# A change to a kernel

A Trainium2 kernel in raw Bass. Each change is traced through the code before it is run; then its result is given, and at the end why.

## The inputs

From the reference program:

~~~python
kernel_name = 'mk_gnn_preln_d2_gnn_r8_5d20ee'
~~~

The reference program's inputs, by name, type and shape:

~~~text
x: float32 [6250, 48]
src: int32 [200000]
dst: int32 [200000]
edge_attr_40: float32 [200000, 40]
edge_weight: float32 [200000]
node_type_119: int32 [6250]
node_vec: float32 [6250]
L0_gnn_Wq: float32 [4, 48, 48]
L0_gnn_gq: float32 [4, 48]
L0_gnn_bq: float32 [4, 48]
L0_gnn_Wk: float32 [4, 48, 48]
L0_gnn_gk: float32 [4, 48]
L0_gnn_bk: float32 [4, 48]
L0_gnn_Wm: float32 [4, 48, 48]
L0_gnn_Wu: float32 [4, 96, 48]
L0_gnn_go: float32 [4, 48]
L0_gnn_bo: float32 [4, 48]
L0_gnn_F1W: float32 [40, 48]
L0_gnn_F1b: float32 [48]
L0_gnn_F2W: float32 [48, 48]
L0_gnn_F2b: float32 [48]
L0_gnn_gn: float32 [48]
L0_gnn_bn: float32 [48]
L0_gnn_emb: float32 [119, 32]
L0_gnn_adapt: float32 [32, 32]
~~~

## The kernel

This version passes the check below. Parts that the changes do not touch are left out, as marked.

~~~python
from contextlib import ExitStack
import concourse.bass as bass
from concourse import mybir
F32, BF16, FP8, I32 = mybir.dt.float32, mybir.dt.bfloat16, mybir.dt.float8e4, mybir.dt.int32
ALU, ACT, AX = mybir.AluOpType, mybir.ActivationFunctionType, mybir.AxisListType
ds = bass.ds
N, E, H, RBF, L, G, NELEM = 6250, 200000, 48, 40, 4, 32, 119
CUT, KSTEP, ALPHA = 6.0, 5, 0.8
P = 128
NB = -(-N // P)
TAIL = N - (NB - 1) * P
NPAD = NB * P
CAP = P
EP = 125
ET = E // EP
NS = 8
SC = ET // NS
JB = 10
CELLS = NB * NB
GRID = CELLS * P
NOV = E // P
F_SRC, F_DST, F_W, F_BS, F_BD, RW = 40, 41, 42, 43, 44, 45
GC = 7
NG = NB // GC
KW = H + 1
DW = 2 * H + 1
GW = H + 1 + G
BIG = 1e30
HALF_PI = 1.5707963267948966
ENGINES = ("sync", "tensor", "vector", "scalar", "gpsimd")
def build(nc, x, src, dst, edge_attr_40, edge_weight, node_type_119, node_vec, Wq, gq, bq, Wk, gk, bk, Wm, Wu, go,
          bo, F1W, F1b, F2W, F2b, gn, bn, emb, adapt, out, debug=None):
    REC = nc.dram_tensor("edge_records", (GRID + NOV * P, RW), F32)
    OHD = nc.dram_tensor("one_hots", (NB, NG, P, 3 * GC * P // 4), F32)
    ADJ = nc.dram_tensor("adjacency", (NB, P, NB * P), BF16)
    rec_rows = REC[0:GRID, :].rearrange("(b p c) w -> b p (c w)", p=P, c=NB)
    rec_extra = REC[GRID:GRID + NOV * P, :].rearrange("(j p) w -> j p w", p=P)
    adj_groups = ADJ[:, :, :].rearrange("b s e -> s b e")
    ctx = ExitStack()
    with ctx:
        def sem(name):
            return ctx.enter_context(nc.semaphore(name))
        order, turn, absorb = sem("order"), sem("turn"), sem("absorb")
        s_load, s_edges, s_pe, s_dve, s_rank, s_idx = (sem(n) for n in
            ("prep_load", "edge_loads", "prep_pe", "prep_dve", "rank_done", "slots_done"))
        s_asm = sem("records_assembled")
        s_scat = [sem(f"records_scattered_{k}") for k in range(10)]
        s_hpe, s_hdve = sem("hist_pe"), sem("hist_dve")
        s_aload = [sem(f"adj_loaded_{k}") for k in range(2)]
        s_apes, s_afold = sem("adj_multiplied"), sem("adj_folded")
        def scope():
            return ExitStack()
        def sb(stack, name, shape, dt=F32):
            return stack.enter_context(nc.sbuf_tensor(name, shape, dt))
        X = sb(ctx, "X", [P, NB, H])
        HN = sb(ctx, "HN", [P, NB, H])
        ACC = sb(ctx, "ACC", [P, NB, KW])
        SMAX = sb(ctx, "SMAX", [P, NB])
        DEG = sb(ctx, "DEG", [P, NB])
        MULT = sb(ctx, "MULT", [P, NB])
        LOGM = sb(ctx, "LOGM", [P, NB])
        STAT = sb(ctx, "STAT", [P, 4, NB])
        iota_f = sb(ctx, "iota_f", [P, P])
        iota_i = sb(ctx, "iota_i", [P, P], I32)
        part_f = sb(ctx, "part_f", [P, 1])
        part_i = sb(ctx, "part_i", [P, 1], I32)
        ident = sb(ctx, "ident", [P, P])
        ident8 = sb(ctx, "ident8", [P, P], FP8)
        ones8 = sb(ctx, "ones8", [P, 1], FP8)
        ones_row = sb(ctx, "ones_row", [1, P])
        half_pi = sb(ctx, "half_pi", [P, 1])
        zero1 = sb(ctx, "zero1", [P, 1])
        LP = sb(ctx, "LP", [P, 6, L, H])
        GN = sb(ctx, "GN", [P, 2, H])
        WQK = sb(ctx, "WQK", [H, L, 2 * H])
        WM = sb(ctx, "WM", [H, L, H])
        WU = sb(ctx, "WU", [H, L, 2, H])
        F1 = sb(ctx, "F1", [RBF, H])
        F1B = sb(ctx, "F1B", [H, 1])
        F2 = sb(ctx, "F2", [H, H])
        F2B = sb(ctx, "F2B", [1, H])
        n_extra = sb(ctx, "n_extra", [1, 1], I32)
        psum = ctx.enter_context(nc.psum_tensor("psum", [P, 8 * 512], F32))
        def bank(b, n=1):
            return psum[:, b * 512:(b + n) * 512]
        with scope() as st:
            src_i, dst_i = sb(st, "src_i", [EP, ET], I32), sb(st, "dst_i", [EP, ET], I32)
            tmp_i = sb(st, "tmp_i", [EP, ET], I32)
# ... lines 89 to 108 left out
            rec_out = sb(st, "rec_out", [EP, 2, NS, 5, RW])
            zeros = sb(st, "zeros", [P, NB * RW])
        ze_tab = sb(ctx, "ze_tab", [P, NB, 2 * G])
        with scope() as st:
            z_row = sb(st, "z_row", [NELEM, NPAD], I32)
            z_hot = sb(st, "z_hot", [NELEM, NPAD])
            EMB = sb(st, "EMB", [NELEM, 2 * G])
            embT = sb(st, "embT", [G, NELEM])
            adapt_sb = sb(st, "adapt_sb", [G, G])
        with scope() as st:
            TD = sb(st, "TD", [P, 3, NB, DW], BF16)
            TS = sb(st, "TS", [P, 3, NB, KW], BF16)
            with scope() as s2:
                HT = sb(s2, "HT", [H, NPAD])
                AT = sb(s2, "AT", [H, NPAD])
                W1 = sb(s2, "W1", [P, NB, DW])
                W2 = sb(s2, "W2", [P, NB, DW])
            with scope() as s2:
                rec = sb(s2, "rec", [P, GC, RW])
                td_row = sb(s2, "td_row", [P, 3, DW], BF16)
                ts_row = sb(s2, "ts_row", [P, 3, KW], BF16)
                oh = sb(s2, "oh", [P, NG, 3, GC, P], FP8)
                oh_d = sb(s2, "oh_d", [P, GC, P], FP8)
                os32 = sb(s2, "os32", [P, GC, P])
                adj_out = sb(s2, "adj_out", [P, GC, P], BF16)
                attrT = sb(s2, "attrT", [RBF, GC * P])
                act1 = sb(s2, "act1", [H, GC * P])
                src_e = sb(s2, "src_e", [P, GC, G])
                gate = sb(s2, "gate", [P, GC, H])
                cw = sb(s2, "cw", [P, 3, GC])
                val = sb(s2, "val", [P, GC, KW])
                xk = sb(s2, "xk", [P, GC, KW])
                runmax = sb(s2, "runmax", [P, P])
                rowmax = sb(s2, "rowmax", [P, 4])
                smax3 = sb(s2, "smax3", [P, 3], BF16)
                S = sb(s2, "S", [P, NB])
                ES = sb(s2, "ES", [P, 2, NB])
                HE = sb(s2, "HE", [P, NB, H])
                VAL = sb(s2, "VAL", [P, NB, KW])
        with scope() as st:
            AJ = sb(st, "AJ", [P, 2, NB, 4 * P], BF16)
            dinv = sb(st, "dinv", [P, NB])
            g_f = sb(st, "g_f", [P, NB, H])
            g_r = sb(st, "g_r", [P, NB, H])
            g3 = sb(st, "g3", [P, NB, 3, H], BF16)
            mm = sb(st, "mm", [P, NB, H])
            rec_l = sb(st, "rec_l", [P, RW])
            ohs_l, ohd_l, ohsT_l = (sb(st, n, [P, P]) for n in ("ohs_l", "ohd_l", "ohsT_l"))
            val_l = sb(st, "val_l", [P, H])
        block = ctx.enter_context(nc.Block())
        def program(name, e):
            count = [0]
            def serial(steps, wait_last=False):
                for who, fn, inc in steps:
                    if who == name:
                        e.wait_ge(order, count[0])
                        fn(e).then_inc(order, inc)
                    count[0] += inc
            def barrier():
                for who in ENGINES:
                    if who == name:
                        e.wait_ge(order, count[0])
                        e.drain().then_inc(order, 1)
                    count[0] += 1
                e.wait_ge(order, count[0])
            turns = e.alloc_register("turns_" + name)
            e.reg_mov(turns, 1)
            if name == "sync":
                e.sem_inc(turn, 1)
            def in_turn(steps):
                off = 0
                for who, fn, inc in steps:
                    if who == name:
                        e.wait_ge(turn, e.snap(turns, min_val=1, max_val=1 << 29) + off)
                        e.sem_inc(absorb, 1)
                        fn(e).then_inc(turn, inc)
                    off += inc
                e.reg_add(turns, turns, off)
            def in_turn_end():
                e.wait_ge(turn, e.snap(turns, min_val=1, max_val=1 << 29))
                e.sem_inc(absorb, 1)
            def sy(fn): return ("sync", fn, 16)
            def po(fn): return ("gpsimd", fn, 1)
            def v(fn): return ("vector", fn, 1)
            def a(fn): return ("scalar", fn, 1)
            def t(fn): return ("tensor", fn, 1)
            def many(fns):
                def run(e):
                    for f in fns:
                        last = f(e)
                    return last
                return run
            def bc(ap, shape):
                return ap.broadcast_to(shape)
            def load_all():
                flat = lambda w: w.rearrange("l h -> (l h)").partition_broadcast(P)
# ... lines 205 to 214 left out
                def mult_main(e):
                    with nc.allow_non_contiguous_dma(reason="one column of node values per block"):
                        return e.dma_start(MULT[:, 0:NB - 1], node_vec[0:(NB - 1) * P].rearrange("(b p) -> p b", p=P))
# ... lines 218 to 243 left out
            def count_cells():
# ... lines 245 to 266 left out
                HG = NS
                groups = ET // HG
                iota49 = lambda n: iota_f[0:EP, 0:NB].unsqueeze(1).broadcast_to([EP, n, NB])
                if name == "vector":
                    e.tensor_scalar(iota_f[:, :], iota_f[:, :], 1.0, None, ALU.subtract).then_inc(s_hdve, 1)
                    e.wait_ge(s_hdve, 1)
                    for g in range(groups):
# ... lines 274 to 276 left out
                        e.tensor_tensor(one_bs[:, g % 2], iota49(HG), bs_f[:, c0:c0 + HG].unsqueeze(2).broadcast_to([EP, HG, NB]), ALU.is_equal)
                        e.tensor_tensor(one_bd[:, g % 2], iota49(HG), bd_f[:, c0:c0 + HG].unsqueeze(2).broadcast_to([EP, HG, NB]), ALU.is_equal).then_inc(s_hdve, 1)
                    e.wait_ge(s_hpe, groups)
                if name == "tensor":
                    for g in range(groups):
                        e.wait_ge(s_hdve, g + 2)
                        for k in range(HG):
                            c = g * HG + k
                            s, i = c // SC, c % SC
                            last = e.matmul(bank(0)[0:NB, s * NB:(s + 1) * NB], one_bs[:, g % 2, k, :], one_bd[:, g % 2, k, :],
                                            start=i == 0, stop=i == SC - 1)
                        last.then_inc(s_hpe, 1)
                tot, over, chunks, before = cell[:, 0], cell[:, 1], cell[:, 2], cell[:, 3]
                steps = [
# ... lines 291 to 312 left out
            def extra_count():
                e.wait_ge(order, count[0])
                e.sem_inc(absorb, 1)
                return e.value_load(n_extra[0:1, 0:1], min_val=0, max_val=NOV)
            def fill_extra():
                barrier()
                n = extra_count()
                with e.If(n > 0):
                    with e.Fori(0, n) as j:
                        in_turn([sy(lambda e: e.dma_start(rec_extra[ds(j, 1), :, :].rearrange("o p w -> (o p) w"), zeros[:, 0:RW]))])
                    in_turn_end()
                barrier()
            def place_edges():
                ITER = SC
# ... lines 327 to 331 left out
                def scattered(i):
                    e.wait_ge(s_scat[i % 10], 16 * NS * (i // 10 + 1))
                at4 = lambda ps, s, w, tot=4: (s // 4) * 512 + (s % 4) * w
                if name == "sync":
                    for b in range(ITER // JB):
                        if b:
                            e.wait_ge(s_asm, 2 * b)
                        e.dma_start(attr_in[:, :, :, :].rearrange("p s i r -> p s (i r)"),
                                    attr[:, :, b * JB * RBF:(b + 1) * JB * RBF]).then_inc(s_edges, 16)
                if name == "scalar":
                    for b in range(ITER // JB):
                        e.wait_ge(s_edges, 16 * (b + 1))
                        for h in range(2):
# ... lines 345 to 348 left out
                            for k in range(5):
                                j = 5 * h + k
                                e.copy(rec_out[:, n % 2, :, k, 0:RBF], attr_in[:, :, j, :])
                                last = e.copy(rec_out[:, n % 2, :, k, RBF:RW], fields_s[:, :, b * JB + j, :])
                            last.then_inc(s_asm, 1)
                if name == "tensor":
                    for i in range(ITER):
                        if i:
                            e.wait_ge(s_rank, i)
                        for s in range(NS):
# ... lines 359 to 361 left out
                            last = e.transpose(bsT[0:NB, o:o + EP], bs_f[:, col:col + 1].broadcast_to([EP, NB]), ident_e)
                        last.then_inc(s_pe, 1)
                        e.wait_ge(s_dve, 2 * i + 1)
                        for s in range(NS):
                            e.matmul(hist_ps[0:NB, s * NB:(s + 1) * NB], one_bs[:, i % 2, s, :], one_bd[:, i % 2, s, :], start=True, stop=True)
                        for s in range(NS):
                            o = at4(None, s, 2 * NB)
                            last = e.matmul(found_ps[0:EP, o:o + 2 * NB], one_bsT[:, s, :], base[:, s, :, :].rearrange("p a b -> p (a b)"), start=True, stop=True)
                        last.then_inc(s_pe, 1)
                if name == "vector":
                    iota49 = iota_f[0:EP, 0:NB].unsqueeze(1).broadcast_to([EP, NS, NB])
                    for i in range(ITER):
# ... lines 374 to 379 left out
                        for h in range(2):
                            last = e.tensor_scalar(one_bsT[:, 4 * h:4 * h + 4, :].rearrange("p s e -> p (s e)"), bsT[0:NB, h * 512:h * 512 + 4 * EP],
                                                   part_f[0:NB, 0:1], None, ALU.is_equal)
                        last.then_inc(s_dve, 1)
                        for s in range(NS):
                            o = at4(None, s, EP)
                            last = e.scalar_tensor_tensor(junk[:, s, :], keyT[0:EP, o:o + EP], key_f[:, s * SC + i:s * SC + i + 1], lower[:, :],
                                                          ALU.is_equal, ALU.mult, accum_out=rank[:, s:s + 1])
                        last.then_inc(s_rank, 1)
                        e.wait_ge(s_pe, 2 * i + 2)
                        for h in range(2):
# ... lines 391 to 394 left out
                        c = [0]
                        def link(ins):
                            c[0] += 1
                            ins.then_inc(s_load, 1)
                            e.wait_ge(s_load, 6 * i + c[0])
                        link(e.tensor_reduce(found[:, :, :], look[:, :, :, :], AX.X, ALU.add))
# ... lines 401 to 408 left out
                if name == "gpsimd":
                    for i in range(ITER):
                        e.wait_ge(s_idx, i + 1)
                        e.wait_ge(s_asm, i // 5 + 1)
                        for s in range(NS):
                            e.indirect_dma_start(REC[:, :], bass.IndirectOffsetOnAxis(ap=slot_i[:, i % 4, s:s + 1], axis=0),
                                                 rec_out[:, (i // 5) % 2, s, i % 5, :], None).then_inc(s_scat[i % 10], 16)
                    for i in range(ITER - 10, ITER):
                        scattered(i)
                barrier()
                serial([v(lambda e: e.tensor_scalar(iota_f[:, :], iota_f[:, :], 1.0, None, ALU.add))])
            def wide(ap, w=H):
                return ap.unsqueeze(2).broadcast_to([P, NB, w])
            def every(ap, w=H):
                return ap.unsqueeze(1).broadcast_to([P, NB, w])
            def normalise(to, of, tmp, g=None, b=None):
                mean, var = STAT[:, 0, :], STAT[:, 1, :]
                steps = [
# ... lines 427 to 440 left out
            def split(parts, of, rest):
                return [
                    a(lambda e: e.copy(parts[0], of)),
                    v(lambda e: e.tensor_tensor(rest, of, parts[0], ALU.subtract)),
                    a(lambda e: e.copy(parts[1], rest)),
                    v(lambda e: e.tensor_tensor(parts[2], rest, parts[1], ALU.subtract)),
                ]
            def transposed(to, of):
                steps = []
                for b0 in range(0, NB, 16):
                    n = min(16, NB - b0)
                    steps += [
                        t(many([lambda e, b0=b0, k=k: e.transpose(bank(0, 4)[0:H, k * P:(k + 1) * P], of[:, b0 + k, 0:H], ident[:, :])
                                for k in range(n)])),
                        a(lambda e, b0=b0, n=n: e.copy(to[:, b0 * P:(b0 + n) * P], bank(0, 4)[0:H, 0:n * P])),
                    ]
                return steps
# ... lines 458 to 498 left out
            def after_gate():
                tot = STAT[:, 2, :]
                serial([
                    v(lambda e: e.tensor_scalar(tot, ACC[:, :, H], 1e-8, None, ALU.max)),
                    v(lambda e: e.reciprocal(STAT[:, 3, :], tot)),
                    v(lambda e: e.tensor_tensor(W1[:, :, 0:H], ACC[:, :, 0:H], wide(STAT[:, 3, :]), ALU.mult)),
                    v(lambda e: e.tensor_tensor(W1[:, :, 0:H], W1[:, :, 0:H], HN[:, :, :], ALU.add)),
                    *normalise(HN[:, :, :], W1[:, :, 0:H], W2[:, :, 0:H], GN[:, 0, :], GN[:, 1, :]),
                ])
# ... lines 508 to 550 left out
            def one(ap):
                return ap
            def bd_of(bd, k, n=1):
                return slice(bd + k, bd + k + n) if isinstance(bd, int) else ds(bd, n)
            def build_one_hots(n, ohg):
                spots = bank(0, 2)
                where = lambda f: rec[:, 0:n, f:f + 1].broadcast_to([P, n, P])
                iotas = iota_f[:, :].unsqueeze(1).broadcast_to([P, n, P])
                flip = lambda of: t(many([lambda e, c=c: e.matmul(spots[:, c * P:(c + 1) * P], of[:, c, :], ident8[:, :], start=True, stop=True) for c in range(n)]))
                take = lambda k: a(lambda e: e.activation(ohg[:, k, 0:n, :], spots[:, 0:n * P].rearrange("p (c e) -> p c e", c=n), ACT.Copy, saturate=False))
                return [
                    v(lambda e: e.tensor_tensor(ohg[:, 2, 0:n, :], iotas, where(F_SRC), ALU.is_equal, saturate=False)),
                    v(lambda e: e.tensor_tensor(oh_d[:, 0:n, :], iotas, where(F_DST), ALU.is_equal, saturate=False)),
                    flip(ohg[:, 2, :, :]), take(0), flip(oh_d[:, :, :]), take(1),
                ]
            def gather(n, spot, hot, rows, width):
                return t(many([lambda e, c=c, k=k: e.matmul(spot(c), hot[:, c, :], rows(c, k)[:, 0:width], start=k == 0, stop=k == 2)
                               for c in range(n) for k in range(3)]))
            def stage_src(bs, w=KW):
                return v(lambda e: e.tensor_copy(ts_row[:, :, 0:w], TS[:, :, ds(bs, 1), 0:w].rearrange("p k o w -> p k (o w)")))
            def stage_dst(bd, w=DW):
                return v(lambda e: e.tensor_copy(td_row[:, :, 0:w], TD[:, :, ds(bd, 1), 0:w].rearrange("p k o w -> p k (o w)")))
            def dst_rows(bd):
                return (lambda c, k: TD[:, k, bd + c, :]) if isinstance(bd, int) else (lambda c, k: td_row[:, k, :])
            src_rows = lambda c, k: ts_row[:, k, :]
            def scatter(n, hots, vals, spot):
                return t(many([lambda e, c=c: e.matmul(spot, hots[:, c, :], vals[:, c, :], start=c == 0, stop=c == n - 1) for c in range(n)]))
            d_spot = lambda c: bank(2, 2)[:, c * P:c * P + DW]
            d_all = lambda n: bank(2, 2)[:, 0:GC * P].rearrange("p (c w) -> p c w", w=P)[:, 0:n, :]
            q_spot = lambda c: bank(4)[:, c * KW:(c + 1) * KW]
            q_all = lambda n, w=KW: bank(4)[:, 0:n * KW].rearrange("p (c w) -> p c w", w=KW)[:, :, 0:w]
            def gate_values(n, ohg, bs, bd):
                both = range(0, n * P, 512)
                return [
# ... lines 585 to 610 left out
                ]
            def degrees(n, bd):
                return [
                    t(many([lambda e, c=c: e.matmul(bank(7)[:, c:c + 1], oh_d[:, c, :], ones8[:, :], start=True, stop=True) for c in range(n)])),
                    v(lambda e: e.tensor_tensor(DEG[:, bd_of(bd, 0, n)], DEG[:, bd_of(bd, 0, n)], bank(7)[:, 0:n], ALU.add)),
                ]
            def adjacency(ohg, bs, g):
                return [
                    t(many([lambda e, c=c: e.matmul(bank(0, 2)[:, c * P:(c + 1) * P], ohg[:, 2, c, :], oh_d[:, c, :], start=True, stop=True) for c in range(GC)])),
                    a(lambda e: e.copy(adj_out[:, :, :], bank(0, 2)[:, 0:GC * P].rearrange("p (c e) -> p c e", c=GC))),
                    sy(lambda e: e.dma_start(ADJ[ds(bs, 1), :, g * GC * P:(g + 1) * GC * P].rearrange("o p w -> (o p) w"),
                                             adj_out[:, :, :].rearrange("p c e -> p (c e)"))),
                    sy(lambda e: e.dma_start(OHD[ds(bs, 1), g, :, :].rearrange("o p w -> (o p) w"), ohg.rearrange("p k c e -> p (k c e)").bitcast(F32))),
                ]
            def load_rec(bs, g):
                return sy(lambda e: e.dma_start(rec[:, :, :].rearrange("p c w -> p (c w)"),
                                                rec_rows[ds(bs, 1), :, g * GC * RW:(g + 1) * GC * RW].rearrange("o p w -> (o p) w")))
            def extra_chunks(body):
                barrier()
                n = extra_count()
                with e.If(n > 0):
                    with e.Fori(0, n) as j:
                        in_turn([sy(lambda e: e.dma_start(rec[:, 0, :], rec_extra[ds(j, 1), :, :].rearrange("o p w -> (o p) w")))])
                        in_turn_end()
                        bs = e.value_load(rec[0:1, 0, F_BS:F_BS + 1].bitcast(I32), min_val=0, max_val=NB - 1)
                        bd = e.value_load(rec[0:1, 0, F_BD:F_BD + 1].bitcast(I32), min_val=0, max_val=NB - 1)
                        in_turn([(who, lambda e: e.drain(), 1) for who in ENGINES])
                        in_turn(body(bs, bd))
                    in_turn_end()
                barrier()
            def gate_pass():
                barrier()
                with e.Fori(0, NB) as bs:
                    in_turn([stage_src(bs, G)])
                    for g in range(NG):
                        ohg = oh[:, g]
                        in_turn([load_rec(bs, g), *build_one_hots(GC, ohg), *adjacency(ohg, bs, g), *degrees(GC, g * GC), *gate_values(GC, ohg, bs, g * GC)])
                in_turn_end()
                extra_chunks(lambda bs, bd: [stage_src(bs, G), stage_dst(bd, GW), *build_one_hots(1, oh[:, 0]), *degrees(1, bd), *gate_values(1, oh[:, 0], bs, bd)])
            def scores(n, ohg, bs, bd, to):
                return [
                    gather(n, d_spot, ohg[:, 1], dst_rows(bd), DW),
                    gather(n, q_spot, ohg[:, 0], src_rows, KW),
                    v(lambda e: e.scalar_tensor_tensor(xk[:, 0:n, 0:RBF], rec[:, 0:n, 0:RBF], 0.1, d_all(n)[:, :, 0:RBF], ALU.mult, ALU.add)),
                    v(lambda e: e.tensor_copy(xk[:, 0:n, RBF:KW], d_all(n)[:, :, RBF:KW])),
                    v(lambda e: e.tensor_tensor(xk[:, 0:n, :], xk[:, 0:n, :], q_all(n), ALU.mult)),
                    v(lambda e: e.tensor_reduce(to, xk[:, 0:n, :], AX.X, ALU.add)),
                ]
            def running_max(n, hots, score):
                return [a(lambda e: e.activation(os32[:, 0:n, :], hots[:, 0:n, :], ACT.Copy, bias=-BIG, scale=BIG))] + [
                    v(lambda e, c=c: e.scalar_tensor_tensor(runmax[:, :], os32[:, c, :], score(c), runmax[:, :], ALU.add, ALU.max)) for c in range(n)]
            def row_max(bs):
                return [
                    t(lambda e: e.transpose(bank(6)[:, 0:P], runmax[:, :], ident[:, :])),
                    v(lambda e: e.tensor_reduce(rowmax[:, 0:1], bank(6)[:, 0:P], AX.X, ALU.max)),
                    v(lambda e: e.tensor_tensor(SMAX[:, ds(bs, 1)], SMAX[:, ds(bs, 1)], rowmax[:, 0:1], ALU.max)),
                ]
            def weights(n, hot, bs, score, es):
                r = rowmax
                return [
                    v(lambda e: e.tensor_copy(r[:, 0:1], SMAX[:, ds(bs, 1)])),
                    v(lambda e: e.tensor_copy(smax3[:, 0:1], r[:, 0:1])),
                    v(lambda e: e.tensor_tensor(r[:, 1:2], r[:, 0:1], smax3[:, 0:1], ALU.subtract)),
                    v(lambda e: e.tensor_copy(smax3[:, 1:2], r[:, 1:2])),
                    v(lambda e: e.tensor_tensor(smax3[:, 2:3], r[:, 1:2], smax3[:, 1:2], ALU.subtract)),
                    t(many([lambda e, c=c: e.matmul(bank(6)[:, 3 * c:3 * c + 3], hot(c), smax3[:, :], start=True, stop=True) for c in range(n)])),
                    v(lambda e: e.tensor_reduce(es[:, 0, 0:n], bank(6)[:, 0:3 * n].rearrange("p (c k) -> p c k", k=3), AX.X, ALU.add)),
                    v(lambda e: e.tensor_tensor(es[:, 0, 0:n], score, es[:, 0, 0:n], ALU.subtract)),
                    v(lambda e: e.tensor_scalar(es[:, 0, 0:n], es[:, 0, 0:n], 20.0, None, ALU.min)),
                    a(lambda e: e.activation(es[:, 1, 0:n], es[:, 0, 0:n], ACT.Exp)),
                ]
            def extra_max(bs, bd):
                return [stage_src(bs), stage_dst(bd), *build_one_hots(1, oh[:, 0]), *scores(1, oh[:, 0], bs, bd, S[:, 0:1]),
                        v(lambda e: e.memset(runmax[:, :], -BIG)),
                        *running_max(1, oh[:, 0, 2], lambda c: S[:, 0:1]), *row_max(bs)]
            def extra_sum(bs, bd):
                return [stage_src(bs), stage_dst(bd), *build_one_hots(1, oh[:, 0]), *scores(1, oh[:, 0], bs, bd, S[:, 0:1]),
                        *weights(1, lambda c: oh[:, 0, 0, 0, :], bs, S[:, 0:1], ES[:, :, :]),
                        v(lambda e: e.tensor_scalar(VAL[:, 0, 0:H], d_spot(0)[:, KW:DW], ES[:, 1, 0:1], None, ALU.mult)),
                        v(lambda e: e.tensor_copy(VAL[:, 0, H:KW], ES[:, 1, 0:1])),
                        a(lambda e: e.copy(os32[:, 0, :], oh[:, 0, 2, 0, :])),
                        scatter(1, os32, VAL, bank(7)[:, 0:KW]),
                        v(lambda e: e.tensor_tensor(ACC[:, ds(bs, 1), :], ACC[:, ds(bs, 1), :], bank(7)[:, 0:KW].unsqueeze(1), ALU.add))]
            def attention_pass():
                extra_chunks(extra_max)
                with e.Fori(0, NB) as bs:
                    in_turn([v(lambda e: e.memset(runmax[:, :], -BIG)), stage_src(bs)])
                    for g in range(NG):
                        ohg = oh[:, g]
                        c0 = g * GC
                        in_turn([
                            load_rec(bs, g),
                            sy(lambda e, ohg=ohg, g=g: e.dma_start(ohg.rearrange("p k c e -> p (k c e)").bitcast(F32), OHD[ds(bs, 1), g, :, :].rearrange("o p w -> (o p) w"))),
                            *scores(GC, ohg, bs, c0, S[:, c0:c0 + GC]),
                            a(lambda e, c0=c0: e.copy(HE[:, c0:c0 + GC, :], d_all(GC)[:, :, KW:DW])),
                            *running_max(GC, ohg[:, 2], lambda c, c0=c0: S[:, c0 + c:c0 + c + 1]),
                        ])
                    in_turn([
                        *row_max(bs),
                        *weights(NB, lambda c: oh[:, c // GC, 0, c % GC, :], bs, S[:, :], ES[:, :, :]),
                        v(lambda e: e.tensor_tensor(VAL[:, :, 0:H], HE[:, :, :], ES[:, 1, :].unsqueeze(2).broadcast_to([P, NB, H]), ALU.mult)),
                        v(lambda e: e.tensor_copy(VAL[:, :, H:KW], ES[:, 1, :].unsqueeze(2))),
                    ])
                    for g in range(NG):
                        in_turn([
                            a(lambda e, g=g: e.copy(os32[:, :, :], oh[:, g, 2, :, :])),
                            t(many([lambda e, g=g, c=c: e.matmul(bank(7)[:, 0:KW], os32[:, c, :], VAL[:, g * GC + c, :],
                                                                 start=g + c == 0, stop=g * GC + c == NB - 1) for c in range(GC)])),
                        ])
                    in_turn([v(lambda e: e.tensor_tensor(ACC[:, ds(bs, 1), :], ACC[:, ds(bs, 1), :], bank(7)[:, 0:KW].unsqueeze(1), ALU.add))])
                in_turn_end()
                extra_chunks(extra_sum)
            def spread_setup():
                serial([
                    v(lambda e: e.tensor_tensor(X[:, :, :], X[:, :, :], HN[:, :, :], ALU.add)),
                    *normalise(HN[:, :, :], X[:, :, :], mm[:, :, :]),
                    v(lambda e: e.tensor_scalar(HN[:, :, :], HN[:, :, :], 0.0, None, ALU.max)),
                    a(lambda e: e.activation(STAT[:, 0, :], DEG[:, :], ACT.Sqrt)),
                    v(lambda e: e.reciprocal(dinv[:, :], STAT[:, 0, :])),
                    v(lambda e: e.tensor_tensor(g_f[:, :, :], HN[:, :, :], wide(dinv[:, :]), ALU.mult)),
                ])
            tiles = [(b, min(4, NB - b)) for b in range(0, NB, 4)]
            def spread_extra(bs, bd):
                hot = lambda to, f: v(lambda e: e.tensor_tensor(to[:, :], iota_f[:, :], rec_l[:, f:f + 1].broadcast_to([P, P]), ALU.is_equal))
                return [
                    hot(ohs_l, F_SRC), hot(ohd_l, F_DST),
                    t(lambda e: e.transpose(bank(4)[:, 0:P], ohs_l[:, :], ident[:, :])),
                    a(lambda e: e.copy(ohsT_l[:, :], bank(4)[:, 0:P])),
                    v(lambda e: e.tensor_copy(val_l[:, :], g_f[:, ds(bs, 1), :].rearrange("p o h -> p (o h)"))),
                    t(lambda e: e.matmul(bank(5)[:, 0:H], ohsT_l[:, :], val_l[:, :], start=True, stop=True)),
                    a(lambda e: e.copy(val_l[:, :], bank(5)[:, 0:H])),
                    t(lambda e: e.matmul(bank(6)[:, 0:H], ohd_l[:, :], val_l[:, :], start=True, stop=True)),
                    v(lambda e: e.tensor_tensor(mm[:, ds(bd, 1), :], mm[:, ds(bd, 1), :], bank(6)[:, 0:H].unsqueeze(1), ALU.add)),
                ]
            def spread_extra_chunks():
                barrier()
                n = extra_count()
                with e.If(n > 0):
                    with e.Fori(0, n) as j:
                        in_turn([sy(lambda e: e.dma_start(rec_l[:, :], rec_extra[ds(j, 1), :, :].rearrange("o p w -> (o p) w")))])
                        in_turn_end()
                        bs = e.value_load(rec_l[0:1, F_BS:F_BS + 1].bitcast(I32), min_val=0, max_val=NB - 1)
                        bd = e.value_load(rec_l[0:1, F_BD:F_BD + 1].bitcast(I32), min_val=0, max_val=NB - 1)
                        in_turn([(who, lambda e: e.drain(), 1) for who in ENGINES])
                        in_turn(spread_extra(bs, bd))
                    in_turn_end()
                barrier()
            def spread_step(k):
                serial(split([g3[:, :, j, :] for j in range(3)], g_f[:, :, :], g_r[:, :, :]))
                barrier()
                for i, (b0, nb) in enumerate(tiles):
# ... lines 762 to 766 left out
                    if name == "tensor":
# ... lines 768 to 770 left out
                        for c in range(nb):
                            spot = bank(2 * (n % 2), 2)[:, c * 256:c * 256 + 3 * H]
                            for bs in range(NB):
                                last = e.matmul(spot, AJ[:, n % 2, bs, c * P:(c + 1) * P], g3[:, bs, :, :].rearrange("p k h -> p (k h)"),
                                                start=bs == 0, stop=bs == NB - 1)
                        last.then_inc(s_apes, 1)
                    if name == "vector":
                        e.wait_ge(s_apes, n + 1)
                        spots = bank(2 * (n % 2), 2).rearrange("p (c w) -> p c w", w=256)[:, 0:nb, 0:3 * H]
                        e.tensor_reduce(mm[:, b0:b0 + nb, :], spots.rearrange("p c (k h) -> p c h k", k=3), AX.X, ALU.add).then_inc(s_afold, 1)
                spread_extra_chunks()
                serial([
# ... lines 783 to 788 left out
            def store():
                serial([
                    v(lambda e: e.tensor_tensor(X[:, :, :], X[:, :, :], mm[:, :, :], ALU.add)),
                    sy(lambda e: e.dma_start(out[0:(NB - 1) * P, :].rearrange("(b p) h -> p b h", p=P), X[:, 0:NB - 1, :])),
                    sy(lambda e: e.dma_start(out[(NB - 1) * P:N, :], X[0:TAIL, NB - 1, :])),
                ])
# ... lines 795 to 831 left out
def kernel(x, src, dst, edge_attr_40, edge_weight, node_type_119, node_vec, L0_gnn_Wq, L0_gnn_gq, L0_gnn_bq, L0_gnn_Wk,
# ... lines 833 to 846 left out
    args = {name: nc.dram_tensor(f"in_{name}", a.shape, mybir.dt.from_np(a.dtype), kind="ExternalInput").ap()
            for name, a in arrays.items()}
    out = nc.dram_tensor("out", (N, H), F32, kind="ExternalOutput").ap()
# ... lines 850 to 853 left out
~~~

## The check

Each version is built for the chip and then run in the instruction-level simulator with its race detector on. The run must end, and the outputs must be finite and agree with the reference within bounds. A version can fail by a data race, a semaphore race, a deadlock, NaN or inf, wrong values, a read of memory that it has not written, or a refusal by the build. The simulator fills memory that was never written with NaN and refuses most reads of bytes that still belong to an earlier tile.

## Change 1, to the kernel above

~~~diff
--- before.py
+++ after.py
@@ -48,6 +48,31 @@
         s_hpe, s_hdve = sem("hist_pe"), sem("hist_dve")
         s_aload = [sem(f"adj_loaded_{k}") for k in range(2)]
         s_apes, s_afold = sem("adj_multiplied"), sem("adj_folded")
+        class Rows:
+            def __init__(self, name, each, owner):
+                self.sem, self.each, self.owner = sem(name), each, owner
+        gathered = Rows("cells_gathered", NG, "tensor")
+        flipped = Rows("maxima_flipped", 1, "tensor")
+        max_gathered = Rows("maxima_gathered", 1, "tensor")
+        summed = Rows("cells_summed", NG, "tensor")
+        dve_link = Rows("dve_link", 3 * NG, "vector")
+        multiplied = Rows("scores_multiplied", NG, "vector")
+        maxed = Rows("cells_maxed", NG, "vector")
+        combined = Rows("maxima_combined", 1, "vector")
+        row_maxed = Rows("row_maximum", 2, "vector")
+        folded = Rows("maxima_folded", 1, "vector")
+        added = Rows("row_added", 1, "vector")
+        carried = Rows("features_carried", NG, "scalar")
+        masked = Rows("masks_ready", NG, "scalar")
+        raised = Rows("weights_raised", 1, "scalar")
+        widened = Rows("one_hots_widened", NG, "scalar")
+        staged = Rows("source_rows_staged", 1, "gpsimd")
+        parted = Rows("maxima_parted", 4, "gpsimd")
+        bounded = Rows("scores_bounded", 2, "gpsimd")
+        weighted = Rows("values_weighted", NG, "gpsimd")
+        all_rows = [gathered, flipped, max_gathered, summed, dve_link, multiplied, maxed, combined, row_maxed, folded,
+                    added, carried, masked, raised, widened, staged, parted, bounded, weighted]
+        s_cells = [[sem(f"cells_loaded_{p}_{g}") for g in range(NG)] for p in range(2)]
         def scope():
             return ExitStack()
         def sb(stack, name, shape, dt=F32):
@@ -141,10 +166,23 @@
                 runmax = sb(s2, "runmax", [P, P])
                 rowmax = sb(s2, "rowmax", [P, 4])
                 smax3 = sb(s2, "smax3", [P, 3], BF16)
-                S = sb(s2, "S", [P, NB])
-                ES = sb(s2, "ES", [P, 2, NB])
-                HE = sb(s2, "HE", [P, NB, H])
-                VAL = sb(s2, "VAL", [P, NB, KW])
+                S1 = sb(s2, "S1", [P, 1])
+                ES = sb(s2, "ES", [P, 2, 1])
+                V1 = sb(s2, "V1", [P, 1, KW])
+            with scope() as s2:
+                cells = sb(s2, "cells", [P, 2, NG, 3, GC, P], FP8)
+                recs = sb(s2, "recs", [P, 2, NG, GC, RW])
+                values = sb(s2, "values", [P, 2, NB, KW])
+                mask = sb(s2, "mask", [P, 2, GC, P])
+                wide_hot = sb(s2, "wide_hot", [P, 2, GC, P])
+                xks = sb(s2, "xks", [P, 2, GC, KW])
+                score = sb(s2, "score", [P, 2, NB])
+                slot_max = sb(s2, "slot_max", [P, GC, P])
+                slot_top = sb(s2, "slot_top", [P, P])
+                top = sb(s2, "top", [P, 4])
+                top3 = sb(s2, "top3", [P, 3], BF16)
+                edge_top = sb(s2, "edge_top", [P, 3, NB])
+                ts2 = sb(s2, "ts2", [P, 2, 3, KW], BF16)
         with scope() as st:
             AJ = sb(st, "AJ", [P, 2, NB, 4 * P], BF16)
             dinv = sb(st, "dinv", [P, NB])
@@ -175,6 +213,18 @@
             e.reg_mov(turns, 1)
             if name == "sync":
                 e.sem_inc(turn, 1)
+            row = e.alloc_register("row_" + name)
+            e.reg_mov(row, 2)
+            loads = [e.alloc_register(f"loads_{k}_{name}") for k in range(2)]
+            for k in range(2):
+                e.reg_mov(loads[k], 0)
+            for r in all_rows:
+                if r.owner == name:
+                    e.sem_inc(r.sem, 2 * r.each)
+            def of_row(what, c, back=0, plain=True):
+                e.wait_ge(what.sem, e.snap(row, min_val=2, max_val=1 << 20) * what.each + (c - back * what.each))
+                if plain:
+                    e.sem_inc(absorb, 1)
             def in_turn(steps):
                 off = 0
                 for who, fn, inc in steps:
@@ -680,45 +730,182 @@
                     a(lambda e: e.activation(es[:, 1, 0:n], es[:, 0, 0:n], ACT.Exp)),
                 ]
             def extra_max(bs, bd):
-                return [stage_src(bs), stage_dst(bd), *build_one_hots(1, oh[:, 0]), *scores(1, oh[:, 0], bs, bd, S[:, 0:1]),
+                return [stage_src(bs), stage_dst(bd), *build_one_hots(1, oh[:, 0]), *scores(1, oh[:, 0], bs, bd, S1[:, 0:1]),
                         v(lambda e: e.memset(runmax[:, :], -BIG)),
-                        *running_max(1, oh[:, 0, 2], lambda c: S[:, 0:1]), *row_max(bs)]
+                        *running_max(1, oh[:, 0, 2], lambda c: S1[:, 0:1]), *row_max(bs)]
             def extra_sum(bs, bd):
-                return [stage_src(bs), stage_dst(bd), *build_one_hots(1, oh[:, 0]), *scores(1, oh[:, 0], bs, bd, S[:, 0:1]),
-                        *weights(1, lambda c: oh[:, 0, 0, 0, :], bs, S[:, 0:1], ES[:, :, :]),
-                        v(lambda e: e.tensor_scalar(VAL[:, 0, 0:H], d_spot(0)[:, KW:DW], ES[:, 1, 0:1], None, ALU.mult)),
-                        v(lambda e: e.tensor_copy(VAL[:, 0, H:KW], ES[:, 1, 0:1])),
+                return [stage_src(bs), stage_dst(bd), *build_one_hots(1, oh[:, 0]), *scores(1, oh[:, 0], bs, bd, S1[:, 0:1]),
+                        *weights(1, lambda c: oh[:, 0, 0, 0, :], bs, S1[:, 0:1], ES[:, :, :]),
+                        v(lambda e: e.tensor_scalar(V1[:, 0, 0:H], d_spot(0)[:, KW:DW], ES[:, 1, 0:1], None, ALU.mult)),
+                        v(lambda e: e.tensor_copy(V1[:, 0, H:KW], ES[:, 1, 0:1])),
                         a(lambda e: e.copy(os32[:, 0, :], oh[:, 0, 2, 0, :])),
-                        scatter(1, os32, VAL, bank(7)[:, 0:KW]),
+                        scatter(1, os32, V1, bank(7)[:, 0:KW]),
                         v(lambda e: e.tensor_tensor(ACC[:, ds(bs, 1), :], ACC[:, ds(bs, 1), :], bank(7)[:, 0:KW].unsqueeze(1), ALU.add))]
+            def attention_row(b, p, now=True, then=True):
+                sl = lambda r: slice(r, r + 1) if isinstance(r, int) else ds(r, 1)
+                q = 1 - p
+                buf = lambda g: (p + g) % 2
+                D = lambda g, c: bank(2 * buf(g), 2)[:, c * P:c * P + DW]
+                Dall = lambda g: bank(2 * buf(g), 2)[:, 0:GC * P].rearrange("p (c w) -> p c w", w=P)
+                Q = lambda g, c: bank(4 + buf(g))[:, c * KW:(c + 1) * KW]
+                Qall = lambda g: bank(4 + buf(g))[:, 0:GC * KW].rearrange("p (c w) -> p c w", w=KW)
+                cols = lambda g: slice(g * GC, (g + 1) * GC)
+                if name == "sync" and now:
+                    for g in range(NG):
+                        of_row(widened, g + 1, back=2)
+                        e.dma_start(cells[:, p, g].rearrange("p k c e -> p (k c e)").bitcast(F32),
+                                    OHD[sl(b), g, :, :].rearrange("o p w -> (o p) w")).then_inc(s_cells[p][g], 16)
+                        e.dma_start(recs[:, p, g].rearrange("p c w -> p (c w)"),
+                                    rec_rows[sl(b), :, g * GC * RW:(g + 1) * GC * RW].rearrange("o p w -> (o p) w")).then_inc(s_cells[p][g], 16)
+                if name == "tensor":
+                    def gathers(g):
+                        if g == 0:
+                            of_row(staged, 1)
+                        if g >= 2:
+                            of_row(multiplied, g - 1)
+                            of_row(carried, g - 1)
+                        else:
+                            of_row(multiplied, g - 1 + NG, back=1)
+                            of_row(carried, g - 1 + NG, back=1)
+                        e.wait_ge(s_cells[p][g], e.snap(loads[p], min_val=0, max_val=1 << 16) * 32 + 32)
+                        e.sem_inc(absorb, 1)
+                        for c in range(GC):
+                            for k in range(3):
+                                e.matmul(D(g, c), cells[:, p, g, 1, c, :], TD[:, k, g * GC + c, :], start=k == 0, stop=k == 2)
+                        for c in range(GC):
+                            for k in range(3):
+                                last = e.matmul(Q(g, c), cells[:, p, g, 0, c, :], ts2[:, p, k, :], start=k == 0, stop=k == 2)
+                        last.then_inc(gathered.sem, 1)
+                    def flip():
+                        of_row(combined, 1, back=1)
+                        e.transpose(bank(6)[:, 0:P], slot_top[:, :], ident[:, :]).then_inc(flipped.sem, 1)
+                    def gather_max():
+                        of_row(parted, 4, back=1)
+                        for c in range(NB):
+                            last = e.matmul(bank(6)[:, P + 3 * c:P + 3 * c + 3], cells[:, q, c // GC, 0, c % GC, :], top3[:, :], start=True, stop=True)
+                        last.then_inc(max_gathered.sem, 1)
+                    def sums(g):
+                        if g == 0:
+                            of_row(added, 1, back=2)
+                        of_row(widened, g + 1, back=1)
+                        of_row(weighted, g + 1, back=1)
+                        for c in range(GC):
+                            last = e.matmul(bank(7)[:, 0:KW], wide_hot[:, g % 2, c, :], values[:, q, g * GC + c, :],
+                                            start=g + c == 0, stop=g * GC + c == NB - 1)
+                        last.then_inc(summed.sem, 1)
+                    plan = [(gathers, 0), (flip,), (gathers, 1), (gather_max,), (gathers, 2), (gathers, 3), (sums, 0), (sums, 1),
+                            (gathers, 4), (sums, 2), (sums, 3), (gathers, 5), (sums, 4), (sums, 5), (gathers, 6), (sums, 6)]
+                    for f, *x in plan:
+                        if now if f is gathers else then:
+                            f(*x)
+                if name == "vector":
+                    links = [0]
+                    def link(ins):
+                        links[0] += 1
+                        ins.then_inc(dve_link.sem, 1)
+                        of_row(dve_link, links[0], plain=False)
+                    def score_cells(g):
+                        of_row(gathered, g + 1)
+                        x1, x2 = xks[:, 0], xks[:, 1]
+                        e.scalar_tensor_tensor(x1[:, :, 0:RBF], recs[:, p, g, :, 0:RBF], 0.1, Dall(g)[:, :, 0:RBF], ALU.mult, ALU.add)
+                        link(e.tensor_copy(x1[:, :, RBF:KW], Dall(g)[:, :, RBF:KW]))
+                        ins = e.tensor_tensor(x2, x1, Qall(g), ALU.mult)
+                        ins.then_inc(multiplied.sem, 1)
+                        of_row(multiplied, g + 1, plain=False)
+                        link(e.tensor_reduce(score[:, p, cols(g)], x2, AX.X, ALU.add))
+                    def max_cells(g):
+                        of_row(masked, g + 1)
+                        for c in range(GC):
+                            s1 = score[:, p, g * GC + c:g * GC + c + 1]
+                            if g == 0:
+                                last = e.tensor_scalar(slot_max[:, c, :], mask[:, buf(g), c, :], s1, None, ALU.add)
+                            else:
+                                last = e.scalar_tensor_tensor(slot_max[:, c, :], mask[:, buf(g), c, :], s1, slot_max[:, c, :], ALU.add, ALU.max)
+                        last.then_inc(maxed.sem, 1)
+                    def take_max():
+                        of_row(flipped, 1, back=1)
+                        e.tensor_reduce(top[:, 0:1], bank(6)[:, 0:P], AX.X, ALU.max).then_inc(row_maxed.sem, 1)
+                        of_row(row_maxed, 1, back=1, plain=False)
+                        e.tensor_tensor(top[:, 1:2], top[:, 0:1], SMAX[:, sl(b - 1)], ALU.max).then_inc(row_maxed.sem, 1)
+                    def fold_max():
+                        of_row(max_gathered, 1, back=1)
+                        e.tensor_reduce(edge_top[:, 0, :], bank(6)[:, P:P + 3 * NB].rearrange("p (c k) -> p c k", k=3), AX.X, ALU.add).then_inc(folded.sem, 1)
+                    def add_row():
+                        of_row(summed, NG, back=1)
+                        e.tensor_tensor(ACC[:, sl(b - 1), :], ACC[:, sl(b - 1), :], bank(7)[:, 0:KW].unsqueeze(1), ALU.add).then_inc(added.sem, 1)
+                    for g in range(NG):
+                        if now:
+                            score_cells(g)
+                            max_cells(g)
+                        if g == 0 and then:
+                            take_max()
+                        if g == 1 and then:
+                            fold_max()
+                    if then:
+                        add_row()
+                    if now:
+                        of_row(maxed, NG, plain=False)
+                        e.tensor_reduce(slot_top[:, :], slot_max[:, :, :].rearrange("p c n -> p n c"), AX.X, ALU.max).then_inc(combined.sem, 1)
+                        for _ in range(dve_link.each - links[0]):
+                            e.sem_inc(dve_link.sem, 1)
+                if name == "scalar":
+                    def carry(g):
+                        if g == 0:
+                            of_row(summed, NG, back=2)
+                        of_row(gathered, g + 1)
+                        e.copy(values[:, p, cols(g), 0:H], Dall(g)[:, :, KW:DW]).then_inc(carried.sem, 1)
+                    def mask_cells(g):
+                        if g >= 2:
+                            of_row(maxed, g - 1)
+                        else:
+                            of_row(maxed, g - 1 + NG, back=1)
+                        e.activation(mask[:, buf(g), :, :], cells[:, p, g, 2, :, :], ACT.Copy, bias=-BIG, scale=BIG).then_inc(masked.sem, 1)
+                    def raise_weights():
+                        of_row(bounded, 2, back=1)
+                        e.activation(values[:, q, :, H:KW], edge_top[:, 2, :].unsqueeze(2), ACT.Exp).then_inc(raised.sem, 1)
+                    def widen(g):
+                        if g >= 2:
+                            of_row(summed, g - 1, back=1)
+                        else:
+                            of_row(summed, g - 1 + NG, back=2)
+                        e.copy(wide_hot[:, g % 2, :, :], cells[:, q, g, 2, :, :]).then_inc(widened.sem, 1)
+                    both = lambda g: [(carry, g), (mask_cells, g)]
+                    plan = [*both(0), *both(1), (raise_weights,), *both(2), (widen, 0), *both(3), (widen, 1), (widen, 2),
+                            *both(4), (widen, 3), (widen, 4), *both(5), (widen, 5), *both(6), (widen, 6)]
+                    for f, *x in plan:
+                        if now if f in (carry, mask_cells) else then:
+                            f(*x)
+                if name == "gpsimd":
+                    def chained(what, c, ins):
+                        ins.then_inc(what.sem, 1)
+                        of_row(what, c, back=1, plain=True)
+                    if now:
+                        of_row(gathered, NG, back=2)
+                        e.tensor_copy(ts2[:, p, :, :], TS[:, :, sl(b), :].rearrange("p k o w -> p k (o w)")).then_inc(staged.sem, 1)
+                    if then:
+                        of_row(row_maxed, 2, back=1)
+                        e.tensor_copy(SMAX[:, sl(b - 1)], top[:, 1:2])
+                        chained(parted, 1, e.tensor_copy(top3[:, 0:1], top[:, 1:2]))
+                        chained(parted, 2, e.tensor_tensor(top[:, 2:3], top[:, 1:2], top3[:, 0:1], ALU.subtract))
+                        chained(parted, 3, e.tensor_copy(top3[:, 1:2], top[:, 2:3]))
+                        e.tensor_tensor(top3[:, 2:3], top[:, 2:3], top3[:, 1:2], ALU.subtract).then_inc(parted.sem, 1)
+                        of_row(folded, 1, back=1)
+                        chained(bounded, 1, e.tensor_tensor(edge_top[:, 1, :], score[:, q, :], edge_top[:, 0, :], ALU.subtract))
+                        e.tensor_scalar(edge_top[:, 2, :], edge_top[:, 1, :], 20.0, None, ALU.min).then_inc(bounded.sem, 1)
+                        of_row(raised, 1, back=1)
+                        for g in range(NG):
+                            e.tensor_tensor(values[:, q, cols(g), 0:H], values[:, q, cols(g), 0:H],
+                                            values[:, q, cols(g), H:KW].broadcast_to([P, GC, H]), ALU.mult).then_inc(weighted.sem, 1)
+                if now:
+                    e.reg_add(row, row, 1)
+                    e.reg_add(loads[p], loads[p], 1)
             def attention_pass():
                 extra_chunks(extra_max)
-                with e.Fori(0, NB) as bs:
-                    in_turn([v(lambda e: e.memset(runmax[:, :], -BIG)), stage_src(bs)])
-                    for g in range(NG):
-                        ohg = oh[:, g]
-                        c0 = g * GC
-                        in_turn([
-                            load_rec(bs, g),
-                            sy(lambda e, ohg=ohg, g=g: e.dma_start(ohg.rearrange("p k c e -> p (k c e)").bitcast(F32), OHD[ds(bs, 1), g, :, :].rearrange("o p w -> (o p) w"))),
-                            *scores(GC, ohg, bs, c0, S[:, c0:c0 + GC]),
-                            a(lambda e, c0=c0: e.copy(HE[:, c0:c0 + GC, :], d_all(GC)[:, :, KW:DW])),
-                            *running_max(GC, ohg[:, 2], lambda c, c0=c0: S[:, c0 + c:c0 + c + 1]),
-                        ])
-                    in_turn([
-                        *row_max(bs),
-                        *weights(NB, lambda c: oh[:, c // GC, 0, c % GC, :], bs, S[:, :], ES[:, :, :]),
-                        v(lambda e: e.tensor_tensor(VAL[:, :, 0:H], HE[:, :, :], ES[:, 1, :].unsqueeze(2).broadcast_to([P, NB, H]), ALU.mult)),
-                        v(lambda e: e.tensor_copy(VAL[:, :, H:KW], ES[:, 1, :].unsqueeze(2))),
-                    ])
-                    for g in range(NG):
-                        in_turn([
-                            a(lambda e, g=g: e.copy(os32[:, :, :], oh[:, g, 2, :, :])),
-                            t(many([lambda e, g=g, c=c: e.matmul(bank(7)[:, 0:KW], os32[:, c, :], VAL[:, g * GC + c, :],
-                                                                 start=g + c == 0, stop=g * GC + c == NB - 1) for c in range(GC)])),
-                        ])
-                    in_turn([v(lambda e: e.tensor_tensor(ACC[:, ds(bs, 1), :], ACC[:, ds(bs, 1), :], bank(7)[:, 0:KW].unsqueeze(1), ALU.add))])
-                in_turn_end()
+                attention_row(0, 0, then=False)
+                with e.Fori(0, (NB - 1) // 2) as i:
+                    attention_row(i * 2 + 1, 1)
+                    attention_row(i * 2 + 2, 0)
+                attention_row(NB, 1, now=False)
                 extra_chunks(extra_sum)
             def spread_setup():
                 serial([
~~~

### Trace

1. Hunks in order.
- Hunk 1 adds 19 counting semaphores (`Rows`, with `each` increments per row) and 14 `s_cells` DMA semaphores.
- Hunk 2 shrinks `S`, `ES`, `VAL` to `S1`, `ES`, `V1`, drops `HE`, and adds a new `s2` scope (`cells`, `recs`, `values`, `mask`, `wide_hot`, `xks`, `score`, `slot_max`, `slot_top`, `top`, `top3`, `edge_top`, `ts2`).
- Hunk 3 adds registers `row` (starts at 2) and `loads`, seeds each semaphore with `2*each`, and defines `of_row`, which waits for `row*each + c - back*each`.
- Hunk 4 renames the extras and replaces the serial row loop by `attention_row`, a two-row pipeline over PSUM banks 0-7 with no `in_turn`.

2. Counts. NB = 49, NG = 7. Calls run b = 0 (`then=False`), b = 1..48, then b = 49 (`now=False`). In the first layer `row` = b+2 during call b. A "now" increment c of row b brings its semaphore to (b+2)*each + c; a "then" increment for row b-1 brings it to (b+1)*each + c, which is `back=1`. Each layer adds 49 rows of each kind and 49 to `row`, so the next layer starts at `row` = 51 with every semaphore at 51*each. `dve_link`: two links per g give 14, and 7 `sem_inc` fill to 21. `loads[0]` rises 25 times a layer and `loads[1]` 24 times, 32 per load each.

3. Space. The new scope per partition: `cells` 37632, `recs` 17640, `values` 19208, `mask` 7168, `wide_hot` 7168, `xks` 2744, `slot_max` 3584, the rest about 2100; about 97 KB. With `TD` 28518, `TS` 14406, `X`, `HN`, `ACC` about 28400 and `ze_tab` 12544, the printed sum is near 190 KB, below 208 KiB by more than 5 KiB. The scope can alias `HT`..`W2` and `rec`..`V1`; `extra_chunks` begins and ends with `barrier()`, which brackets the pipeline on both sides.

4. Can the plans deadlock? Tensor `flip` waits `combined` of row b-1, the last vector step of the previous call. `gather_max` needs `parted` 4, from gpsimd after `row_maxed` 2, from `take_max` after `max_cells(0)`, which needs only `gathers(0)` and `mask_cells(0)`. `raise_weights` needs `bounded`, from `fold_max` after `max_cells(1)`; scalar has done `both(1)` before it. `widen(2)` follows `both(3)` and waits `summed` 1; `sums(0)` follows `gathers(3)` and needs `widened` 1, issued earlier. `gathers(4)` needs `carried` 3, done. `sums(4)` needs `widen(4)`, which needs `sums(2)`, earlier on tensor. Each wait points backwards, so no cycle forms.

5. Is `cells[:, p, g]` reloaded too early? Sync waits `of_row(widened, g + 1, back=2)`: widen g of row b-2. Scalar issues `widen(0)` after `raise_weights`, whose wait follows `bounded`, `folded` and `max_gathered`, so `gather_max`, `score_cells` (reader of `recs`) and the gathers of row b-2 are complete. `mask_cells` of that row precede `maxed` and `combined`. Closed by that wait. For b = 0 and 1 in layer one the targets are g+1 and 7+g+1 against a seed of 14, so they pass at once on fresh buffers.

6. PSUM banks. D uses banks 0-1 or 2-3 (7*128 = 896 columns, each 97-wide spot inside a bank), Q uses 4 or 5 (343 columns). `buf` at g = 6 is p and the next row starts at 1-p, so alternation holds. `gathers(g)` waits `multiplied` and `carried` two back. Bank 6: `flip` waits `combined`, issued after `fold_max` of the earlier call; `gather_max` follows `take_max` through `parted`; columns end at 128+147 = 275. Bank 7: `sums(0)` waits `added` of row b-2.

Two readers of one bank remain. After `of_row(gathered, g + 1)`, vector reads `Dall(g)[:, :, 0:RBF]` and `[RBF:KW]`, while scalar `carry` reads `Dall(g)[:, :, KW:DW]` after the same wait. At b = 0, g = 0 both wait for `gathered` ≥ 15 and nothing else blocks them: `summed` target 7 is below the seed 14. Both read banks 0 and 1 on all 128 partitions. The Trainium skill, "PSUM — Partial Sum Buffer", states that a ScalarE read with a VectorE read in one bank and quadrant collides, disjoint columns included. The removed loop ran `scores` and the `HE` copy through `in_turn`, and that ordering is gone. No wait in `carry` names `multiplied`, and none in `score_cells` names `carried`. This is an unordered bank conflict on the first group.

7. Same-engine chains on vector. `slot_max[:, c, :]` is written in `max_cells(g-1)` and read in `max_cells(g)`. No wait on `maxed` stands on vector, but `link` waits in `score_cells(g)` wait on later vector instructions. The wait on `maxed` behind `masked` g+1 is for g-1, that is group g-2. The ordering rests on in-order completion of the vector queue. Likewise `x1[:, :, 0:RBF]` is written by an instruction with no increment, covered by the link on the next copy. The PSUM page calls the queue strict FIFO; these are plausible closures, with some risk. `x1` overwrite at g+1 follows the `multiplied` wait, and `x2` follows the reduce link.

8. GpSimd operands are all SBUF: `TS`, `ts2`, `top`, `top3`, `edge_top`, `score`, `values`, `SMAX`. Each read-after-write is chained. `top[:, 1:2]` is rewritten by the next `take_max`, ordered through `combined`, which follows `fold_max` and `parted`. `score[:, q]` is rewritten in call b+1 after `add_row` waited `summed`, which follows `weighted` and `bounded`. `values[:, p]` in `carry(0)` waits `summed` NG `back=2`. `ts2[:, p]` waits `gathered` `back=2`. The products by `values[..., H:KW]` need `carried` of row b-1, which scalar issued before `raise_weights`.

9. First reads. `slot_max` is written at g == 0 before any max; `top3` is written column by column before `gather_max`; `values[..., H:KW]` by `raise_weights`. `mask_cells` reads `cells` after `carry` waited on `gathered`, which follows `s_cells`. No unwritten read appears.

10. Semaphores. `s_cells[p][g]` takes two DMAs and the wait is for the full 32, with one slot in flight. The filler `e.sem_inc(dve_link.sem, 1)` is a sequencer increment issued after the last link wait of the row, before the first of the next, so the waited values are met by one increment each. The seeds come from the owner before its other increments. A detector complaint here is possible but comes later than b = 0, g = 0.

11. Weighing. Counts, space and the wait graph close. The scalar and vector reads of the D banks are unordered on every schedule from the first group of the first layer, ahead of any semaphore doubt. Whether the detector flags two reads of one bank is the uncertain part; the skill treats the pair as a collision. The forecast is a data race as a PSUM bank conflict.

Verdict before the run: it fails with a data race (chance of passing: 27 in 100).

### Result

The version failed with a data race.

~~~text
PsumBankConflict: PSUM bank conflict (core 0): DVE READ(psum) and the earlier Activation READ(psum) both use PSUM bank 0, partitions 0-31, and nothing orders them: the earlier instruction is Activation instruction #2838 and engine DVE is only synchronized with Activation instructions through #2837.
Prior Instruction I-53028 : ACT TensorCopy out=[dt.float32@values_set:[[4802, 128], [49, 7], [1, 48]]] in=[dt.float32@psum_set+49:[[4096, 128], [128, 7], [1, 48]]]  update:S[features_carried]++1
Current Instruction I-44698 : DVE TensorScalarPtr out=[dt.float32@xks_set:[[686, 128], [49, 7], [1, 40]]] in=[dt.float32@recs_set:[[4410, 128], [45, 7], [1, 40]], 0.1, dt.float32@psum_set:[[4096, 128], [128, 7], [1, 40]]] op0=AluOpType.mult reverse0=False op1=AluOpType.add reverse1=False apply_transpose=False is_tensor_scalar_addr=False is_scalar_tensor_tensor=True is_tensor_tensor_scan=False negate_second_output=False 
~~~

## Trying a fix

Step 6 found it: prior ACT read at psum column 49 is `carry(0)`; current DVE read from column 0, width 40, is `score_cells(0)`. Both use bank 0. Waiting for `multiplied` in `carry` orders every group after both DVE reads.

~~~diff
--- before.py
+++ after.py
@@ -854,4 +854,5 @@
                             of_row(summed, NG, back=2)
                         of_row(gathered, g + 1)
+                        of_row(multiplied, g + 1)
                         e.copy(values[:, p, cols(g), 0:H], Dall(g)[:, :, KW:DW]).then_inc(carried.sem, 1)
                     def mask_cells(g):
~~~

The product that raises `multiplied` follows both D reads on vector, and the next gathers into those banks already wait for `carried`. No cycle appears: `score_cells(g)` needs `gathered`, while only the later `max_cells(g)` needs scalar's mask. Counts and space stay unchanged. The main risk is a second fault that the early stop hid, in the semaphore seeds or the dynamically indexed pipeline; the remaining waits look closed. Chance of passing: 77 in 100.

The patched version passed the check.

The pass confirms the order that `carry` lacked; the patched version was not run on a chip. The patch cures the fault. It holds `carry(g)` behind the two D reads in `score_cells(g)`, as the rule asks, and also behind the product, which reads no D bank; `mask_cells(g)`, next in scalar's plan, stands behind that wait too. The `gathered` wait kept in `carry` is now implied by `multiplied`. A wait for `carried` in `score_cells` would be another place to mend.

## Why change 1 failed

The rule comes from the Trainium skill, "PSUM — Partial Sum Buffer": two engines in one bank and quadrant collide, reads against reads and disjoint columns included. Before the change, `in_turn` ran `scores` and the `HE` copy one after the other. By that page, if the two reads overlapped in time, a chip would raise `PSUM_COLLISION` and colliding readers mostly get wrong data (not run on a chip).

The trace in hindsight. Step 6 decided it, with the right pair, banks and lost `in_turn` ordering. The message settles step 11's doubt: two reads of one bank are flagged. The printed patterns on `values_set` and `recs_set` carry no offset, so p = 0 and g = 0; the row is not printed, so b = 0 is likely, not shown.

Step 7 is false in "No wait on `maxed` stands on vector": `of_row(maxed, NG, plain=False)` stands there before the reduce into `slot_top`. Between `max_cells(g-1)` and `max_cells(g)` there is none, and the step's figure for `masked` g+1, group g-2, is right. The pass of the patched version bears out its closure by the `link` waits and in-order completion on vector, and step 10's doubt about the filler increments brought no complaint.

To carry over. When a serial chain is replaced by per-engine waits, list for each PSUM bank and quadrant every engine that touches it. Accesses by two different engines to one bank and quadrant need an order between them, reads against reads and disjoint columns included; a wait of both on the same producer semaphore gives none.
